# A change to a kernel

A Trainium2 kernel in raw Bass. Each change is traced through the code before it is run; then its result is given, and at the end why.

## The inputs

From the reference program:

~~~python
kernel_name = 'mk_early_fusion_d2_tok_img1024_r4_b6b0b3'
~~~

The reference program's inputs, by name, type and shape:

~~~text
x: float32 [32, 3, 96, 96]
txt: float32 [32, 32, 256]
L0_tok_ln1_g: float32 [768]
L0_tok_ln1_b: float32 [768]
L0_tok_W_proj: float32 [768, 256]
L0_tok_b_proj: float32 [256]
L0_tok_ln2_g: float32 [256]
L0_tok_ln2_b: float32 [256]
L0_tok_cls_token: float32 [1, 1, 256]
L0_tok_pos_emb: float32 [1, 37, 256]
L0_attn_w_qkv: float32 [256, 768]
L0_attn_w_proj: float32 [256, 256]
L0_attn_b_proj: float32 [256]
L0_ffn_Wr: float32 [256, 8]
L0_ffn_W1: float32 [8, 256, 1024]
L0_ffn_W2: float32 [8, 1024, 256]
L1_attn_weight: float32 [4096, 256]
L1_ffn_clip_x: float32 [1]
L1_ffn_clip_down: float32 [1]
L1_ffn_w_gate: float32 [704, 256]
L1_ffn_w_up: float32 [704, 256]
L1_ffn_w_down: float32 [256, 704]
~~~

## The kernel

This version passes the check below. Parts that the changes do not touch are left out, as marked.

~~~python
from contextlib import ExitStack
import concourse.bass as bass
from concourse import mybir
F32 = mybir.dt.float32
F32R = mybir.dt.float32r
BF16 = mybir.dt.bfloat16
I32 = mybir.dt.int32
U32 = mybir.dt.uint32
ALU = mybir.AluOpType
ACT = mybir.ActivationFunctionType
X = mybir.AxisListType.X
EPS = 1e-5
NB = 32
NPT = 36
NT = 69
D = 256
NH = 16
HD = D // NH
# ... lines 19 to 23 left out
NE = 8
CAP = NB * NT // NE
FF = 1024
CH = NH // 4
HALF = 8 * NT
# ... lines 29 to 33 left out
def clear(nc, used):
    with nc.Block() as block:
        @block.sync
        def _(sp):
            for s in used:
                sp.sem_clear(s)
def tokens(nc, k, ins):
    with ExitStack() as ctx:
        sb = lambda n, s, d=F32: ctx.enter_context(nc.sbuf_tensor(n, s, d))
        used = []
        sem = lambda n: used.append(ctx.enter_context(nc.semaphore(n))) or used[-1]
# ... lines 45 to 51 left out
        g2 = sb("tok_g2", [NPT, D])
        pos = sb("tok_pos", [NPT, D])
        b2 = sb("tok_b2", [NPT, D])
# ... lines 55 to 60 left out
        zt = sb("tok_zt", [128, 2, NB, NPT])
        st2 = sb("tok_st2", [NPT, NB, 6])
        mv2 = sb("tok_mv2", [NPT, NB, 2])
        rs2 = sb("tok_rs2", [NPT, NB])
        zn = [sb(f"tok_zn{i}", [NPT, 4, D]) for i in range(2)]
# ... lines 66 to 86 left out
        nmr = sb("tok_nmr", [NPT, NB])
# ... lines 88 to 91 left out
        block = ctx.enter_context(nc.Block())
        @block.sync
        def _(sp):
            for hh in range(SIDE):
                g, q = hh // 4, hh % 4
                src = ins["x"][:, :, PIX * hh:PIX * hh + PIX, :].rearrange("b c r w -> b c (r w)")
                dst = img[g][32 * q:32 * q + 32].rearrange("b (c r) w -> b c (r w)", c=3)
                sp.dma_start(dst, src).then_inc(s_img[g], 16)
            sp.dma_start(k.H[NPT + 1:NT, :, :], ins["txt"].rearrange("b s d -> s b d")).then_inc(s_txt, 16)
            attention_loads(sp, k, ins)
            sp.wait_ge(s_zero, 1)
            rows = k.xd.rearrange("(g p j) d -> g p (j d)", p=92, j=6)
            for g in range(NE * CAP // (92 * 6)):
                sp.dma_start(rows[g], zero[:]).then_inc(k.s_xd0, 16)
            k.xd0 = 16 * (NE * CAP // (92 * 6))
            sp.wait_ge(s_crow, 1)
            sp.dma_start(k.H[NPT:NPT + 1, :, :], cls[0:1, :].unsqueeze(1).broadcast_to([1, NB, D])).then_inc(s_cls, 16)
            sp.wait_ge(s_txt, 16)
            sp.wait_ge(s_cls, 16)
        @block.scalar
        def _(act):
# ... lines 113 to 118 left out
            act.dma_start(g2[:], row("L0_tok_ln2_g").broadcast_to([NPT, D])).then_inc(s_row, 16)
            act.dma_start(b2[:], row("L0_tok_ln2_b").broadcast_to([NPT, D])).then_inc(s_row, 16)
            act.dma_start(pos[:], ins["L0_tok_pos_emb"][0, 1:NPT + 1, :]).then_inc(s_row, 16)
# ... lines 122 to 140 left out
            for q in range(NB // 4):
# ... lines 142 to 144 left out
                for j in range(4):
                    b = 4 * q + j
                    i = act.activation(zn[q % 2][:, j, :], bk[2 * (q % 4) + j // 2][0:NPT, D * (j % 2):D * (j % 2) + D],
# ... lines 148 to 150 left out
        def _(pool):
            attention_zeros(pool, k)
            pool.memset(zero[:], 0.0).then_inc(s_zero, 1)
            for g in range(2):
                pool.wait_ge(s_mv, g + 1)
                pool.tensor_scalar(rs[g][:], mv[g][:, :, 1], EPS, None, ALU.add).then_inc(s_ve, 1)
                pool.wait_ge(s_ve, g + 1)
                pool.tensor_tensor(rs[g][:], rs[g][:], k.mhalf[0:size[g], 0:SIDE], ALU.pow).then_inc(s_rs, 1)
            def positions(q):
                pool.wait_ge(s_zg, q + 1)
                pool.tensor_tensor(k.H[0:NPT, 4 * q:4 * q + 4, :], zn[q % 2][:],
                                   pos[:].unsqueeze(1).broadcast_to([NPT, 4, D]), ALU.add).then_inc(s_pos, 1)
            for q in range(NB // 4):
                pool.wait_ge(s_mv2, q + 1)
                v = rs2[:, 4 * q:4 * q + 4]
                pool.tensor_scalar(v, mv2[:, 4 * q:4 * q + 4, 1], EPS, None, ALU.add).then_inc(s_ve2, 1)
                pool.wait_ge(s_ve2, q + 1)
                pool.tensor_tensor(v, v, k.mhalf[0:NPT, 0:4], ALU.pow).then_inc(s_rs2, 1)
                if q >= 2:
                    positions(q - 2)
            positions(NB // 4 - 2)
            positions(NB // 4 - 1)
        @block.vector
        def _(dve):
# ... lines 175 to 188 left out
            for w in range(SIDE):
                for g in range(2):
                    v = img[g][:, :, PIX * w:PIX * w + PIX]
                    o = xn[g][:, w, :].rearrange("p (r x) -> p r x", x=PIX)
                    i = dve.tensor_scalar(o, v, mv[g][:, w, 0:1], rs[g][:, w:w + 1], ALU.subtract, ALU.mult)
                i.then_inc(s_xn, 1)
            dve.wait_ge(s_col, 48)
            for w in range(3):
                for c in range(1, 6, 2):
# ... lines 198 to 200 left out
                    dve.tensor_scalar(xt[w % 2][:, c, :], bk[c % 2][:, 0:384],
                                      g1[:, c % 2, c // 2:c // 2 + 1], b1[:, c % 2, c // 2:c // 2 + 1],
                                      ALU.mult, ALU.add).then_inc(s_te[1], 1)
            def stats(q):
                dve.wait_ge(s_zt, q + 1)
                for j in range(4):
                    i = dve.bn_stats(st2[:, 4 * q + j, :],
                                     bk[2 * (q % 4) + j // 2][0:NPT, D * (j % 2):D * (j % 2) + D])
# ... lines 209 to 213 left out
            def gain(q):
                dve.wait_ge(s_zn, q + 1)
                z = zn[q % 2][:]
                dve.tensor_tensor(z, z, g2[:].unsqueeze(1).broadcast_to([NPT, 4, D]), ALU.mult).then_inc(s_zg, 1)
            stats(0)
            for q in range(NB // 4):
# ... lines 220 to 223 left out
                dve.scalar_tensor_tensor(nmr[:, v], mv2[:, v, 0], -1.0, rs2[:, v], ALU.mult, ALU.mult).then_inc(s_nmr, 1)
# ... lines 225 to 228 left out
        def _(pe):
# ... lines 230 to 252 left out
            for q in range(NB // 4):
                if q >= 4:
                    pe.wait_ge(s_zn, q - 3)
                for j in range(4):
                    for e in range(2):
                        o = D * (j % 2) + 128 * e
                        i = pe.transpose(bk[2 * (q % 4) + j // 2][0:NPT, o:o + 128], zt[:, e, 4 * q + j, :],
# ... lines 260 to 262 left out
def attention_tables(nc, k, ctx):
    sb = lambda n, s, d=F32: ctx.enter_context(nc.sbuf_tensor(n, s, d))
# ... lines 265 to 268 left out
    k.vp = [sb(f"at_vp{i}", [NT, 2, NH, HP]) for i in range(2)]
    k.s_at_w = k.sem("s_at_w")
    k.s_at_z = k.sem("s_at_pads_zeroed")
    k.AT_LOADS = 2 * 3 + NH + 2
# ... lines 273 to 276 left out
def attention_loads(sp, k, ins):
# ... lines 278 to 282 left out
    for j in range(2):
        sp.dma_start(k.bo[:, j, :], ins["L0_attn_b_proj"].rearrange("(a d) -> a d", a=1)
                     .broadcast_to([NT, D])).then_inc(k.s_at_w, 16)
# ... lines 286 to 291 left out
def attention(nc, k, ins):
    with ExitStack() as ctx:
        sb = lambda n, s, d=F32: ctx.enter_context(nc.sbuf_tensor(n, s, d))
        used = []
        sem = lambda n: used.append(ctx.enter_context(nc.semaphore(n))) or used[-1]
        two = lambda n, s, d=F32: [sb(f"{n}{i}", s, d) for i in range(2)]
        four = lambda n, s, d=F32: [sb(f"{n}{i}", s, d) for i in range(4)]
        H = k.H
# ... lines 300 to 304 left out
        qT = two("at_qT", [128, 2, W2T])
        kT = two("at_kT", [128, 2, W2T])
        kd = two("at_kd", [128, 2, 2, HALF])
# ... lines 308 to 317 left out
        s_kd = [sem(f"s_at_kd{j}") for j in range(2)]
        s_S, s_mx, s_sub, s_exp, s_sum, s_rc, s_nrm = (
            sem(f"s_at_{n}") for n in ("scores", "max", "sub", "exp", "sum", "recip", "norm"))
        s_T, s_te, s_PV, s_xa, s_xd, s_hb = (
            sem(f"s_at_{n}") for n in ("turned", "turned_sb", "pv", "out_by_act", "out_by_dve", "bias"))
        sc = k.ps[:, 0:2, :]
        tb = k.ps[:, 2:4, :]
        vb = k.ps[:, 4:6, :]
# ... lines 326 to 340 stand in the diff
            return i * 8 + (4 * q + u)
        def after(i, q):
            return (i, 1) if q == 0 else (i + 1, 0)
        def later(i, q, u, d):
            if u + d < 4:
                return i, q, u + d
            if isinstance(i, int) and 2 * i + q == LAST:
# ... lines 348 to 351 left out
        def drained(eng, u):
            eng.wait_ge(s_drained[u[0]], u[1] + 1)
# ... lines 354 to 356 left out
        def all_pairs(eng, pair):
# ... lines 358 to 362 left out
            pair(LAST // 2, 0, True, True, False)
            pair(LAST // 2, 1, False, True, False)
        block = ctx.enter_context(nc.Block())
        @block.tensor
        def _(pe):
# ... lines 368 to 370 left out
            def front(i, q, what, u):
                if what == HT:
# ... lines 373 to 379 left out
                elif what == V:
# ... lines 381 to 385 left out
                else:
                    b = fill(u)
                    for m in range(2):
                        for c in range(2):
                            x = pe.matmul(b[:, W2T * m:W2T * m + W2T],
                                          k.wqk[:, c, what - Q, 128 * m:128 * m + 128], hT[q][:, c, :],
                                          start=(c == 0), stop=(c == 1))
# ... lines 393 to 400 stand in the diff
                for c in range(2):
                    x = pe.matmul(sc[0:NT, c, 0:CW], qT[q][:, h, NT * j:NT * j + NT],
                                  kd[q][:, j, h, CW * c:CW * c + CW], start=True, stop=True)
                x.then_inc(s_S, 1)
# ... lines 405 to 435 left out
            def back(q, up, u):
                drained(pe, up)
# ... lines 438 to 443 left out
            def pair(i, q, nxt, prev, ln):
                ni, nq = after(i, q)
                bi, bq = before(i, q)
                for u in range(4):
                    turn(i, q, u)
# ... lines 449 to 462 stand in the diff
                        back(bq, use(i, q, PROJ), use(i, q, BACK))
# ... lines 464 to 469 stand in the diff
            drained(pe, use0(HT))
            for w in (Q, K, V):
                front(0, 0, w, use0(w))
            scores(0, 0, 0)
# ... lines 474 to 476 left out
            project(LAST // 2, 1, use(*end, PROJ))
            back(1, use(*end, PROJ), use(*end, BACK))
        @block.scalar
        def _(act):
            def copy(dst, src):
                return act.activation(dst, src, ACT.Copy)
            def to_sb(dst, u):
                b = filled(act, u)
                copy(dst[:].rearrange("p c t -> p (c t)"), b[:, 0:2 * W2T]).then_inc(s_drained[u[0]], 1)
# ... lines 486 to 498 left out
            def pair(i, q, nxt, prev, ln):
                ni, nq = after(i, q)
                bi, bq = before(i, q)
                for u in range(4):
# ... lines 503 to 517 stand in the diff
            exps(0, 0, 0)
            exps(0, 0, 1)
            all_pairs(act, pair)
            to_sb(pT[1], use(PAIRS // 2, 0, PROJ))
        @block.vector
        def _(dve):
# ... lines 524 to 534 left out
            def ln_apply(i, q):
                dve.wait_ge(s_rs, i * 2 + (q + 1))
                for j in range(2):
                    x = dve.tensor_scalar(hn[q][:, j, :], k.sample(i * 4 + (2 * q + j)), mv[q][:, j, 0:1],
                                          rs[q][:, j:j + 1], ALU.subtract, ALU.mult)
                x.then_inc(s_hn, 1)
            def less_max(i, q, u):
# ... lines 542 to 548 left out
                dve.tensor_tensor(e, s, m.unsqueeze(3).broadcast_to([NT, 2, 4, NT]), ALU.subtract).then_inc(s_sub, 1)
# ... lines 550 to 563 left out
            def v_pad(q, u):
                b = filled(dve, u)
                dve.tensor_copy(k.vp[q][:, :, :, 0:HD].rearrange("p j h e -> p (j h) e"),
                                b[0:NT, :].rearrange("p (g e) -> p g e", e=HD)).then_inc(s_drained[u[0]], 1)
# ... lines 568 to 571 left out
            def pair(i, q, nxt, prev, ln):
                ni, nq = after(i, q)
                bi, bq = before(i, q)
                for u in range(4):
                    n1, n2 = later(i, q, u, 1), later(i, q, u, 2)
                    if n1:
# ... lines 578 to 588 stand in the diff
                        ln_apply(i + 1, q)
            for q in range(2):
                ln_stats(0, q)
                ln_apply(0, q)
            v_pad(0, use0(V))
            less_max(0, 0, 0)
# ... lines 595 to 597 left out
            add_proj(LAST // 2, 1, use(PAIRS // 2, 0, BACK))
        @block.gpsimd
        def _(pool):
            def ln_rstd(i, q):
                pool.wait_ge(s_ve, i * 2 + (q + 1))
                pool.tensor_tensor(rs[q][:], rs[q][:], k.mhalf[0:NT, 0:2], ALU.pow).then_inc(s_rs, 1)
            def norm(i, q, u):
                pool.wait_ge(s_rc, unit(i, q, u) + 1)
# ... lines 606 to 618 stand in the diff
                pool.tensor_tensor(h, h, k.bo[:].rearrange("p j d -> p (j d)"), ALU.add).then_inc(s_hb, 1)
            def pair(i, q, nxt, prev, ln):
# ... lines 621 to 640 stand in the diff
    clear(nc, used)
def route(nc, k, ins):
    G = 4
    with ExitStack() as ctx:
        sb = lambda n, s, d=F32: ctx.enter_context(nc.sbuf_tensor(n, s, d))
        used = []
        sem = lambda n: used.append(ctx.enter_context(nc.semaphore(n))) or used[-1]
# ... lines 648 to 680 left out
        block = ctx.enter_context(nc.Block())
        @block.sync
        def _(sp):
            sp.dma_start(wr[:], ins["L0_ffn_Wr"].rearrange("(c p) e -> p c e", p=128)).then_inc(s_w, 16)
            weights.load(sp)
            for e in range(2):
                expert_weights(sp, k, ins, e, e)
            for q in range(2):
                sp.wait_ge(s_sc[q], 16 * G * GN // 2)
        @block.tensor
        def _(pe):
# ... lines 692 to 722 left out
        def _(act):
            def group(i, q):
                n = i * 2 + q
                act.wait_ge(s_T, n + 1)
                act.activation(xT[q][:], k.ps[:, 0:2, 0:G * NT], ACT.Copy).then_inc(s_xT, 1)
                act.wait_ge(s_dl, n + 1)
                act.activation(dl[q][:], dl[q][:], ACT.Exp).then_inc(s_e, 1)
            weights.sigmoid(act)
            for n in range(GN):
                group(n // 2, n % 2)
                if n == 2:
                    weights.rounded(act, 0)
                    weights.rounded(act, 1)
                if n == 3:
                    weights.rounded(act, 2)
                    weights.whole(act)
                if n == 4:
                    weights.turned(act, 0)
                if n == 5:
                    weights.turned(act, 1)
                if n == 6:
                    weights.turned_down(act)
        @block.gpsimd
        def _(pool):
# ... lines 747 to 765 left out
            pool.affine_select(out=tri[:], in_=tri[:], compare_op=ALU.not_equal, fill=1.0, base=-NPT,
                               pattern=[[0, NT]], channel_multiplier=1).then_inc(s_c, 1)
            pool.wait_ge(s_c, 4)
            pool.memset(tri[:, NPT:NPT + 1], 0.0).then_inc(s_c, 1)
            rstd(0, 0)
            rstd(0, 1)
            pool.wait_ge(k.s_xd0, k.xd0)
# ... lines 773 to 780 left out
        def _(dve):
# ... lines 782 to 792 left out
            def ln_apply(i, q):
# ... lines 794 to 796 left out
                for j in range(G):
                    x = dve.tensor_scalar(xm[q][:, j, :], k.sample(i * 8 + (4 * q + j)), mv[q][:, j, 0:1],
                                          rs[q][:, j:j + 1], ALU.subtract, ALU.mult)
                x.then_inc(s_x, 1)
            def route_group(i, q):
# ... lines 802 to 806 left out
                b4 = lambda v: v.unsqueeze(2).broadcast_to([NT, G, NE])
# ... lines 808 to 831 left out
                step(dve.tensor_tensor(own[:].rearrange("p g e -> p (g e)"),
                                       oh[q][:].rearrange("p g e -> p (g e)"),
                                       bk[4 + q][0:NT, 0:G * NE], ALU.mult))
                step(dve.tensor_reduce(rk[:], own[:], X, ALU.add))
                step(dve.tensor_scalar(kp[:], rk[:], float(CAP), None, ALU.is_lt))
                step(dve.scalar_tensor_tensor(ad[:], ix[:], float(CAP), rk[:], ALU.mult, ALU.add))
                step(dve.tensor_scalar(ad[:], ad[:], float(NE * CAP), None, ALU.subtract))
                step(dve.tensor_tensor(ad[:], ad[:], kp[:], ALU.mult))
# ... lines 840 to 848 left out
                step(dve.tensor_tensor(k.gate[:, bass.ds(i * 8 + 4 * q, G)], se[:], kp[:], ALU.mult))
# ... lines 850 to 869 left out
def expert_weights(sp, k, ins, e, q):
    pick = lambda n: ins[n][bass.ds(e, 1), :, :].rearrange("a r c -> (a r) c")
    sp.dma_start(k.w1[q][:], pick("L0_ffn_W1").rearrange("(c p) f -> p c f", p=128)).then_inc(k.s_w1[q], 16)
    sp.dma_start(k.w2[q][:], pick("L0_ffn_W2").rearrange("(f p) d -> p f d", p=128)).then_inc(k.s_w2[q], 16)
def experts(nc, k, ins):
    R, J = 92, 3
    NF = FF // 128
    with ExitStack() as ctx:
        sb = lambda n, s, d=F32: ctx.enter_context(nc.sbuf_tensor(n, s, d))
        sem = lambda n: ctx.enter_context(nc.semaphore(n))
# ... lines 880 to 892 left out
        s_out = [sem(f"s_ex_out{i}") for i in range(2)]
        bk = k.bank
        LAST = NE // 2 - 1
# ... lines 896 to 898 left out
        block = ctx.enter_context(nc.Block())
        @block.gpsimd
        def _(pool):
            tied_weights(nc, k, ins, pool, wst, s_win, s_whi, s_wlo)
        @block.sync
        def _(sp):
            def load(i, q):
                if not (isinstance(i, int) and i == 0):
                    sp.wait_ge(s_T, i * 2 + (q - 1))
                sp.dma_start(xe[q][:], pick(xd, i * 2 + q)).then_inc(s_xe[q], 16)
            def weights(i, q):
                sp.wait_ge(s_y, i * 2 + (q - 1))
                expert_weights(sp, k, ins, i * 2 + q, q)
            def store(i, q):
                sp.wait_ge(s_ye, i * 2 + (q + 1))
                sp.dma_start(pick(yd, i * 2 + q), ye[q][:]).then_inc(s_out[q], 16)
            load(0, 0)
            load(0, 1)
            with sp.Fori(1, NE // 2) as i:
                for q in range(2):
                    load(i, q)
                    weights(i, q)
                    store(i - 1, q)
            store(LAST, 0)
            store(LAST, 1)
            for q in range(2):
                sp.wait_ge(s_out[q], 16 * (NE // 2))
        @block.tensor
        def _(pe):
# ... lines 928 to 937 left out
            def expert(i, q, nxt, prev=True):
                n = i * 2 + q
                pe.wait_ge(s_xT, n + 1)
                pe.wait_ge(k.s_w1[q], i * 16 + 16)
                for f in range(NF):
                    if not (isinstance(i, int) and i == 0 and q == 0 and f < 2):
                        pe.wait_ge(s_hs[f % 2], n * (NF // 2) + f // 2)
                    for c in range(2):
                        x = pe.matmul(bk[2 + f % 2][:, 0:CAP], k.w1[q][:, c, 128 * f:128 * f + 128],
# ... lines 947 to 952 left out
                pe.wait_ge(k.s_w2[q], i * 16 + 16)
# ... lines 954 to 957 left out
                for c in range(2):
                    for f in range(NF):
                        x = pe.matmul(bk[4 + c][:, 0:CAP], k.w2[q][:, f, 128 * c:128 * c + 128], hid[q][:, f, :],
# ... lines 961 to 975 left out
            with pe.Fori(1, LAST) as i:
                expert(i, 0, True)
                expert(i, 1, True)
            expert(LAST, 0, True)
            expert(LAST, 1, False)
            back(LAST, 1)
        @block.scalar
        def _(act):
            def expert(i, q):
                n = i * 2 + q
                for f in range(0, NF, 2):
                    act.wait_ge(s_h, n * NF + f + 1)
                    act.activation(hid[q][:, f, :], bk[2][:, 0:CAP], ACT.Relu).then_inc(s_hs[0], 1)
                act.wait_ge(s_y, n + 1)
                act.activation(yT[q][:], k.ps[:, 4:6, 0:CAP], ACT.Copy).then_inc(s_yT, 1)
            with act.Fori(0, NE // 2) as i:
                expert(i, 0)
                expert(i, 1)
        @block.vector
        def _(dve):
# ... lines 996 to 998 left out
            def outputs(i, q):
                dve.wait_ge(s_B, i * 2 + (q + 1))
                if not (isinstance(i, int) and i == 0):
                    dve.wait_ge(s_out[q], i * 16)
# ... lines 1003 to 1016 left out
            with dve.Fori(1, LAST) as i:
                expert(i, 0, True)
                expert(i, 1, True)
            expert(LAST, 0, True)
            expert(LAST, 1, False)
            outputs(LAST, 1)
def tied_weights(nc, k, ins, pool, wst, s_in, s_hi, s_lo):
# ... lines 1024 to 1028 left out
    for g in range(4):
        flat = lambda t: t.rearrange("p h c e -> p (h c e)")
        hi, lo, src = flat(k.wlh[:, 4 * g:4 * g + 4]), flat(k.wll[:, 4 * g:4 * g + 4]), flat(wst[g % 2][:])
# ... lines 1032 to 1039 left out
def tied_attention(nc, k, ins):
    with ExitStack() as ctx:
        sb = lambda n, s, d=F32: ctx.enter_context(nc.sbuf_tensor(n, s, d))
        used = []
        sem = lambda n: used.append(ctx.enter_context(nc.semaphore(n))) or used[-1]
        two = lambda n, s, d=F32: [sb(f"{n}{i}", s, d) for i in range(2)]
        four = lambda n, s, d=F32: [sb(f"{n}{i}", s, d) for i in range(4)]
        yg = [two(f"ta_row{p}_", [NT, D]) for p in range(2)]
# ... lines 1048 to 1067 left out
        s_xh, s_xl, s_F, s_yT = (sem(f"s_ta_{n}") for n in ("xhi", "xlo", "front", "yT"))
# ... lines 1069 to 1084 left out
        QUADS = NB // 4
        LAST = QUADS - 1
        zero = lambda n: isinstance(n, int) and n == 0
        def later(Q, u, d):
            if u + d < 8:
                return Q, u + d
            if isinstance(Q, int) and Q == LAST:
# ... lines 1092 to 1095 left out
        def all_quads(eng, quad):
            quad(0, True, True)
            with eng.Fori(1, LAST) as Q:
                quad(Q, False, True)
            quad(LAST, False, False)
        block = ctx.enter_context(nc.Block())
        @block.tensor
        def _(pe):
            def front(Q, p):
                pe.wait_ge(s_xn, Q * 2 + (p + 1))
                for c in range(2):
                    for j in range(2):
                        o = W2T * c + NT * j
                        x = pe.transpose(vb[:, 1, o:o + NT], xn[p][:, j, 128 * c:128 * c + 128],
                                         k.ident[0:NT, 0:NT])
                x.then_inc(s_F, 1)
# ... lines 1112 to 1152 left out
            def times_w(Q, u, part):
# ... lines 1154 to 1158 left out
                for t in (range(3), range(3, 8))[part]:
                    c, h = t // 4, t % 4
                    w_hi = k.wlh[:, 4 * g + h, c, 128 * e:128 * e + 128]
                    w_lo = k.wll[:, 4 * g + h, c, 128 * e:128 * e + 128]
# ... lines 1163 to 1171 left out
            def quad(Q, first, nxt):
                for u in range(8):
# ... lines 1174 to 1183 left out
                    if fr:
                        front(Q + 1, u - 5)
# ... lines 1186 to 1210 left out
            pe.wait_ge(s_add, 2 * LAST + 1)
            back(LAST, 1)
        @block.scalar
        def _(act):
# ... lines 1215 to 1267 left out
        def _(dve):
# ... lines 1269 to 1337 left out
            def next_max(Q, p):
                m = Q * 2 + (p + 1)
                dve.wait_ge(s_rs2, m)
                for j in range(2):
                    b = Q * 4 + (2 * p + j)
                    x = dve.tensor_scalar(y2[:, j, :], k.sample(b), k.mv[:, bass.ds(b, 1), 0],
                                          k.rs[:, bass.ds(b, 1)], ALU.subtract, ALU.mult)
# ... lines 1345 to 1378 left out
            for p in range(2):
                add(LAST, p)
                next_stats(LAST, p)
                next_var(LAST, p)
            next_max(LAST, 0)
            dve.wait_ge(s_mx, 2 * LAST + 1)
            next_max(LAST, 1)
        @block.gpsimd
        def _(pool):
# ... lines 1388 to 1409 left out
            def diagonal(Q, u):
# ... lines 1411 to 1414 left out
                mask = k.mask[:, 4 * (g % 2):4 * (g % 2) + 4]
                pool.tensor_tensor(yd[u % 4][:].rearrange("p (j h t) -> p j h t", j=2, h=4),
                                   y.unsqueeze(2).broadcast_to([128, 2, 4, NT]),
                                   mask.unsqueeze(1).unsqueeze(3).broadcast_to([128, 2, 4, NT]),
                                   ALU.mult).then_inc(s_yd, 1)
            def norm(Q, u):
                pool.wait_ge(s_rc, unit(Q, u) + 1)
                e = eb[u % 4][:].rearrange("p (h t) -> p h t", h=8)
                pool.tensor_tensor(e, e, rc[u % 4][:].unsqueeze(2).broadcast_to([NT, 8, NT]),
                                   ALU.mult).then_inc(s_nrm, 1)
# ... lines 1425 to 1455 left out
            next_rstd(LAST, 0)
            next_rstd(LAST, 1)
# ... lines 1458 to 1475 left out
class MlpWeights:
    def __init__(self, nc, k, ins, ctx, sem):
        sb = lambda n, s, d=F32: ctx.enter_context(nc.sbuf_tensor(n, s, d))
        self.k, self.ins = k, ins
# ... lines 1480 to 1490 left out
    def load(self, sp):
# ... lines 1492 to 1498 left out
        for j, n in enumerate(("x", "down")):
            sp.dma_start(self.clip[:, j:j + 1], self.ins[f"L1_ffn_clip_{n}"].rearrange("(a b) -> a b", a=1)
                         .broadcast_to([128, 1])).then_inc(self.s_clip, 16)
# ... lines 1502 to 1507 left out
    def scales(self, dve):
# ... lines 1509 to 1514 left out
        for s in (k.sg, k.su, self.sd):
            x = dve.tensor_scalar(s[:], s[:], 1.0 / QMAX, None, ALU.mult)
# ... lines 1517 to 1551 left out
    def turn_down(self, pe):
# ... lines 1553 to 1561 left out
        for c in range(2):
            x = pe.matmul(k.bank[6][0:NT, 128 * c:128 * c + 128], self.sd[:, c:c + 1].broadcast_to([128, NT]),
# ... lines 1564 to 1579 left out
def mlp(nc, k, ins, out):
# ... lines 1581 to 1583 left out
    with ExitStack() as ctx:
        sb = lambda n, s, d=F32: ctx.enter_context(nc.sbuf_tensor(n, s, d))
        sem = lambda n: ctx.enter_context(nc.semaphore(n))
# ... lines 1587 to 1597 left out
        with ExitStack() as c2:
            s_g, s_gd, s_i = (sem(f"s_ml_{n}") for n in ("gmax", "over_partitions", "inverse"))
            with nc.Block() as block:
                @block.vector
                def _(dve):
                    dve.tensor_reduce(gmx[:], k.amx[:], X, ALU.max).then_inc(s_g, 1)
                    dve.wait_ge(s_gd, 1)
                    dve.scalar_tensor_tensor(sx[:], amax[:], 1.0 / QMAX, sig[:, 0:1], ALU.mult, ALU.mult).then_inc(s_g, 1)
                    dve.wait_ge(s_g, 2)
                    dve.reciprocal(ix[:], sx[:]).then_inc(s_i, 1)
                    dve.tensor_scalar(sg[:], sg[:], sx[:, 0:1], None, ALU.mult)
                    dve.tensor_scalar(su[:], su[:], sx[:, 0:1], None, ALU.mult)
                    dve.wait_ge(s_i, 1)
                    dve.tensor_scalar(k.rs[:], k.rs[:], ix[0:NT, 0:1], None, ALU.mult)
                @block.gpsimd
                def _(pool):
                    pool.wait_ge(s_g, 1)
                    pool.partition_all_reduce(amax[:], gmx[:], 128, bass.bass_isa.ReduceOp.max).then_inc(s_gd, 1)
        with ExitStack() as c2:
            xq = [c2.enter_context(nc.sbuf_tensor(f"ml_xq{i}", [NT, G, D], F32)) for i in range(2)]
            xb = [c2.enter_context(nc.sbuf_tensor(f"ml_xb{i}", [NT, G, D], BF16)) for i in range(2)]
            xT = [c2.enter_context(nc.sbuf_tensor(f"ml_xT{i}", [128, 2, GT], BF16)) for i in range(2)]
            gt = [c2.enter_context(nc.sbuf_tensor(f"ml_gt{i}", [128, GT], F32)) for i in range(2)]
            magic = c2.enter_context(nc.sbuf_tensor("ml_magic", [128, 2], F32))
# ... lines 1622 to 1624 left out
            with nc.Block() as block:
                @block.gpsimd
                def _(pool):
                    pool.memset(hmx[:], 0.0).then_inc(s_z, 1)
                    pool.memset(hh[:, MI - 1, :], 0.0).then_inc(s_z, 1)
                    pool.memset(magic[:, 0:1], ROUND).then_inc(s_z, 1)
                    pool.memset(magic[:, 1:2], -ROUND).then_inc(s_z, 1)
                    pool.wait_ge(s_g, 1)
                    pool.partition_all_reduce(amax[:], gmx[:], 128, bass.bass_isa.ReduceOp.max).then_inc(s_gd, 1)
                @block.tensor
                def _(pe):
# ... lines 1636 to 1674 left out
                def _(act):
# ... lines 1676 to 1721 left out
                def _(dve):
                    def scaled(i, q):
                        if not (isinstance(i, int) and i == 0):
                            dve.wait_ge(s_xb, i * 2 + (q - 1))
                        for j in range(G):
                            b = i * (2 * G) + (q * G + j)
                            x = dve.tensor_scalar(xq[q][:, j, :], k.sample(b), k.mv[:, bass.ds(b, 1), 0],
                                                  k.rs[:, bass.ds(b, 1)], ALU.subtract, ALU.mult)
# ... lines 1730 to 1739 left out
                    def group(i, q, nxt):
                        n = i * 2 + q
                        for m in range(MI):
# ... lines 1743 to 1749 left out
                            dve.scalar_tensor_tensor(h, bk[4 + m % 2][0:p, 0:GT], su[0:p, m:m + 1],
                                                     gt[m % 2][0:p, :], ALU.mult, ALU.mult).then_inc(s_h, 1)
# ... lines 1752 to 1766 left out
                    dve.scalar_tensor_tensor(sh[:], amax[:], 1.0 / QMAX, sig[:, 1:2], ALU.mult, ALU.mult).then_inc(s_g, 1)
                    dve.wait_ge(s_g, 2)
                    dve.reciprocal(ih[:], sh[:])
                    dve.tensor_scalar(srow[:], srow[:], sh[0:NT, 0:1], None, ALU.mult)
        with ExitStack() as c2:
            hq = [c2.enter_context(nc.sbuf_tensor(f"ml_hq{i}", [128, MI, GT], F32)) for i in range(2)]
            hb = [c2.enter_context(nc.sbuf_tensor(f"ml_hb{i}", [128, MI, G, NT + 1], BF16)) for i in range(2)]
            dn = [c2.enter_context(nc.sbuf_tensor(f"ml_dn{i}", [NT, G, D], F32)) for i in range(2)]
            magic = c2.enter_context(nc.sbuf_tensor("ml_magic2", [128, 1], F32))
            s_z, s_q1, s_q2, s_hb, s_D, s_dn, s_res = (
                sem(f"s_md_{n}") for n in ("zero", "q1", "q2", "hb", "down", "scaled", "residual"))
            s_out = sem("s_out")
            with nc.Block() as block:
                @block.sync
                def _(sp):
                    with sp.Fori(0, GN) as g:
                        sp.wait_ge(s_res, g + 1)
                        for a, b, c in ((0, NPT, 1), (NPT, NPT + 1, 0), (NPT + 1, NT, NPT + 1)):
                            sp.dma_start(out[bass.ds(g * G, G), c:c + b - a, :].rearrange("b s d -> s b d"),
                                         k.H[a:b, bass.ds(g * G, G), :]).then_inc(s_out, 16)
                    sp.wait_ge(s_out, 48 * GN)
                @block.gpsimd
                def _(pool):
                    pool.memset(magic[:], -ROUND).then_inc(s_z, 1)
                    with pool.Fori(0, GN // 2) as i:
                        for q in range(2):
                            pool.wait_ge(s_dn, i * (2 * G) + (q * G + G))
                            h = k.samples(i * (2 * G) + q * G, G)
                            pool.tensor_tensor(h, h, dn[q][:].rearrange("p j d -> p (j d)"), ALU.add).then_inc(s_res, 1)
                @block.vector
                def _(dve):
                    def scaled(i, q):
# ... lines 1799 to 1802 left out
                        dve.tensor_scalar(hq[q][:], h, ih[:, 0:1], QMAX, ALU.mult, ALU.min).then_inc(s_q1, 1)
# ... lines 1804 to 1806 left out
                    def group(i, q, nxt):
# ... lines 1808 to 1811 left out
                        for j in range(G):
                            dve.wait_ge(s_D, i * (2 * G) + (q * G + j + 1))
                            dve.tensor_tensor(dn[q][:, j, :], bk[j % 4][0:NT, 0:D], srow[:], ALU.mult).then_inc(s_dn, 1)
# ... lines 1815 to 1823 left out
                def _(act):
                    act.wait_ge(s_z, 1)
                    def whole(i, q):
                        n = i * 2 + q
                        act.wait_ge(s_q2, n + 1)
                        if not (isinstance(i, int) and i == 0):
                            act.wait_ge(s_D, i * (2 * G) + (q * G - G))
                        act.activation(hb[q][:, :, :, 0:NT].rearrange("p m j t -> p (m j) t"),
                                       hq[q][:].rearrange("p m (j t) -> p (m j) t", j=G), ACT.Identity,
                                       bias=magic[:, 0:1]).then_inc(s_hb, 1)
                    whole(0, 0)
                    whole(0, 1)
                    with act.Fori(1, GN // 2) as i:
                        whole(i, 0)
                        whole(i, 1)
                @block.tensor
                def _(pe):
                    def group(i, q):
                        pe.wait_ge(s_hb, i * 2 + (q + 1))
                        for j in range(G):
                            if not (isinstance(i, int) and i == 0 and q == 0):
                                pe.wait_ge(s_dn, i * (2 * G) + (q * G + j - G + 1))
                            for m in range(MI):
                                p = PART[m]
                                x = pe.matmul(bk[j % 4][0:NT, 0:D], hb[q][0:p, m, j, 0:NT], wdT[0:p, m, :],
                                              start=(m == 0), stop=(m == MI - 1))
                            x.then_inc(s_D, 1)
                    group(0, 0)
                    group(0, 1)
# ... lines 1853 to 1859 stand in the diff
        k = Shared()
        k.ps = ctx.enter_context(nc.psum_tensor("ps", [128, 8, 512], F32))
        k.bank = [k.ps[:, b, :] for b in range(8)]
        k.H = sb("H", [NT, NB, D])
        k.sample = lambda b: k.H[:, bass.ds(b, 1), :].rearrange("p a d -> p (a d)")
        k.samples = lambda b, n: k.H[:, bass.ds(b, n), :].rearrange("p a d -> p (a d)")
        k.ident = sb("ident", [128, 128])
        k.mhalf = sb("minus_half", [128, 8])
        k.mask = sb("head_mask", [128, 8])
        k.sem = sem
# ... lines 1870 to 1874 left out
        k.xd = nc.dram_tensor("expert_rows", (NE * CAP, D), F32).ap()
        k.yd = nc.dram_tensor("expert_outputs", (NE * CAP, D), F32).ap()
        k.s_xd0 = sem("s_table_zeroed")
        mlp_tables(nc, k, sb, sem)
# ... lines 1879 to 1903 stand in the diff
    with nc.Block() as block:
        @block.gpsimd
        def _(pool):
            pool.memset(k.mhalf[:], -0.5)
            pool.memset(k.mask[:], 1.0).then_inc(s_mask, 1)
            pool.wait_ge(s_mask, 1)
            pool.affine_select(out=k.mask[:], in_=k.mask[:], compare_op=ALU.is_ge, fill=0.0, base=0,
                               pattern=[[-HD, 8]], channel_multiplier=1).then_inc(s_mask, 1)
            pool.wait_ge(s_mask, 2)
            pool.affine_select(out=k.mask[:], in_=k.mask[:], compare_op=ALU.is_ge, fill=0.0, base=HD - 1,
                               pattern=[[HD, 8]], channel_multiplier=-1)
            pool.memset(k.ident[:], 0.0).then_inc(s_zero, 1)
# ... lines 1916 to 1935 stand in the diff
    from concourse import mybir as _mybir
    from concourse.bass_utils import run_bass_kernel_spmd as _run
    nc = _bacc.Bacc("TRN2", target_bir_lowering=False, num_devices=1)
    arrays, args = {}, {}
    for name in _INS:
        a = _np.ascontiguousarray(inputs[name])
# ... lines 1942 to 1947 stand in the diff
~~~

## The check

Each version is built for the chip and then run in the instruction-level simulator with its race detector on. The run must end, and the outputs must be finite and agree with the reference within bounds. A version can fail by a data race, a semaphore race, a deadlock, NaN or inf, wrong values, a read of memory that it has not written, or a refusal by the build. The simulator fills memory that was never written with NaN and refuses most reads of bytes that still belong to an earlier tile.

## Change 1, to the kernel above

~~~diff
--- before.py
+++ after.py
@@ -326,15 +326,16 @@
         mb = [k.bank[6], k.bank[7]]
         LAST = PAIRS - 1
         HT, Q, K, V, PROJ, BACK = range(6)
+        NTH = {HT: 0, K: 1, PROJ: 2, Q: 0, V: 1, BACK: 2}
         def use(i, q, what):
-            b, idx = what % 2, what // 2
+            b = what % 2
             if isinstance(i, int) and i == 0 and q == 0:
-                return b, 2 + idx
+                return b, 2 + NTH[what]
             if isinstance(i, int) and 2 * i + q == LAST:
-                return b, 3 * LAST + 1 + idx - 2
+                return b, 3 * LAST + 1
             if isinstance(i, int) and 2 * i + q == PAIRS:
-                return b, 3 * LAST + 2 + idx - 2
-            return b, i * 6 + (3 * q + 1 + idx)
+                return b, 3 * LAST + 2
+            return b, i * 6 + (3 * q + 1 + NTH[what])
         def use0(what):
             return what % 2, what // 2
         def unit(i, q, u):
@@ -393,8 +394,7 @@
                 x.then_inc(s_full[u[0]], 1)
             def scores(i, q, u):
                 j, h = u // 2, u % 2
-                if h == 0:
-                    pe.wait_ge(s_kd[j], i * 2 + (q + 1))
+                pe.wait_ge(s_kd[j], i * 4 + (2 * q + h + 1))
                 n = unit(i, q, u)
                 if not (isinstance(n, int) and n == 0):
                     pe.wait_ge(s_sub, n)
@@ -449,14 +449,12 @@
                     if nxt and u == 0:
                         front(ni, nq, HT, use(i, q, HT))
                     n2 = later(i, q, u, 2)
+                    if nxt and u == 2:
+                        drained(pe, use(i, q, Q))
                     if n2:
                         scores(*n2)
-                    if nxt and u == 0:
-                        drained(pe, use(i, q, HT))
+                    if nxt and u == 1:
                         front(ni, nq, Q, use(i, q, Q))
-                        front(ni, nq, K, use(i, q, K))
-                    if nxt and u == 1:
-                        front(ni, nq, V, use(i, q, V))
                     if prev and u == 2:
                         project(bi, bq, use(i, q, PROJ))
                     if prev and u == 3:
@@ -464,6 +462,11 @@
                     if u == 0:
                         drained(pe, use0(V) if isinstance(i, int) and (i, q) == (0, 0) else use(*before(i, q), V))
                     weigh(i, q, u)
+                    if nxt and u == 0:
+                        drained(pe, use(i, q, HT))
+                        front(ni, nq, K, use(i, q, K))
+                    if nxt and u == 1:
+                        front(ni, nq, V, use(i, q, V))
             pe.wait_ge(k.s_at_w, 16 * k.AT_LOADS)
             pe.wait_ge(k.s_at_z, 3)
             front(0, 0, HT, use0(HT))
@@ -503,15 +506,16 @@
                     turned(i, q, u)
                     if nxt and u == 0:
                         to_sb(hT[nq], use(i, q, HT))
+                    if nxt and u == 1:
                         to_sb(qT[nq], use(i, q, Q))
                     n2 = later(i, q, u, 2)
                     if n2:
                         exps(*n2)
-                    if nxt and u == 0:
-                        to_sb(kT[nq], use(i, q, K))
                     if prev and u == 2:
                         to_sb(pT[bq], use(i, q, PROJ))
                     out_heads(i, q, u)
+                    if nxt and u == 0:
+                        to_sb(kT[nq], use(i, q, K))
             to_sb(hT[0], use0(HT))
             to_sb(qT[0], use0(Q))
             to_sb(kT[0], use0(K))
@@ -578,11 +582,11 @@
                         sums(*n1)
                     if n2:
                         less_max(*n2)
-                    if nxt and u == 1:
-                        v_pad(nq, use(i, q, V))
                     out_heads(i, q, u)
                     if prev and u == 3:
                         add_proj(bi, bq, use(i, q, BACK))
+                    if nxt and u == 1:
+                        v_pad(nq, use(i, q, V))
                     if ln and u == 0:
                         ln_stats(i + 1, q)
                     if ln and u == 2:
@@ -606,13 +610,11 @@
                 e = eb[u][:].rearrange("p (h t) -> p h t", h=8)
                 pool.tensor_tensor(e, e, rc[u][:].unsqueeze(2).broadcast_to([NT, 8, NT]),
                                    ALU.mult).then_inc(s_nrm, 1)
-            def k_diag(i, q, j, u):
+            def k_diag(i, q, j, m, u):
                 drained(pool, u)
-                for m in range(2):
-                    x = pool.tensor_tensor(kd[q][:, j, m, :].rearrange("p (h t) -> p h t", h=8),
-                                           kT[q][:, m, NT * j:NT * j + NT].unsqueeze(1).broadcast_to([128, 8, NT]),
-                                           k.mask[:].unsqueeze(2).broadcast_to([128, 8, NT]), ALU.mult)
-                x.then_inc(s_kd[j], 1)
+                pool.tensor_tensor(kd[q][:, j, m, :].rearrange("p (h t) -> p h t", h=8),
+                                   kT[q][:, m, NT * j:NT * j + NT].unsqueeze(1).broadcast_to([128, 8, NT]),
+                                   k.mask[:].unsqueeze(2).broadcast_to([128, 8, NT]), ALU.mult).then_inc(s_kd[j], 1)
             def bias(i, q, u):
                 drained(pool, u)
                 h = k.samples(i * 4 + 2 * q, 2)
@@ -621,20 +623,24 @@
                 ni, nq = after(i, q)
                 for u in range(4):
                     n1 = later(i, q, u, 1)
+                    if nxt and u == 1:
+                        k_diag(ni, nq, 0, 0, use(i, q, K))
                     if n1:
                         norm(*n1)
-                    if nxt and u == 0:
-                        k_diag(ni, nq, 0, use(i, q, K))
-                    if nxt and u == 1:
-                        k_diag(ni, nq, 1, use(i, q, K))
+                    if nxt and u == 2:
+                        k_diag(ni, nq, 0, 1, use(i, q, K))
+                        k_diag(ni, nq, 1, 0, use(i, q, K))
+                    if nxt and u == 3:
+                        k_diag(ni, nq, 1, 1, use(i, q, K))
                     if ln and u == 1:
                         ln_rstd(i + 1, q)
                     if prev and u == 3:
                         bias(*before(i, q), use(i, q, BACK))
             for q in range(2):
                 ln_rstd(0, q)
-            k_diag(0, 0, 0, use0(K))
-            k_diag(0, 0, 1, use0(K))
+            for j in range(2):
+                for m in range(2):
+                    k_diag(0, 0, j, m, use0(K))
             norm(0, 0, 0)
             all_pairs(pool, pair)
             bias(LAST // 2, 1, use(PAIRS // 2, 0, BACK))
@@ -1853,7 +1859,7 @@
                     with pe.Fori(1, GN // 2) as i:
                         group(i, 0)
                         group(i, 1)
-def build(nc, ins, out, stages):
+def build(nc, ins, out):
     with ExitStack() as ctx:
         sb = lambda n, s, d=F32: ctx.enter_context(nc.sbuf_tensor(n, s, d))
         sem = lambda n: ctx.enter_context(nc.semaphore(n))
@@ -1879,25 +1885,20 @@
         attn = ExitStack()
         attention_tables(nc, k, attn)
         tokens(nc, k, ins)
-        if stages > 1:
-            attention(nc, k, ins)
+        attention(nc, k, ins)
         attn.close()
-        if stages > 2:
-            with ExitStack() as tied:
-                k.wlh = tied.enter_context(nc.sbuf_tensor("tied_w_hi", [128, NH, 2, D], F32R))
-                k.wll = tied.enter_context(nc.sbuf_tensor("tied_w_lo", [128, NH, 2, D], F32R))
-                with ExitStack() as moe:
-                    k.w1 = [moe.enter_context(nc.sbuf_tensor(f"w1_{q}", [128, 2, FF], F32)) for q in range(2)]
-                    k.w2 = [moe.enter_context(nc.sbuf_tensor(f"w2_{q}", [128, FF // 128, D], F32)) for q in range(2)]
-                    k.s_w1 = [sem(f"s_w1_{q}") for q in range(2)]
-                    k.s_w2 = [sem(f"s_w2_{q}") for q in range(2)]
-                    route(nc, k, ins)
-                    experts(nc, k, ins)
-                tied_attention(nc, k, ins)
-        if stages > 4:
-            mlp(nc, k, ins, out)
-            return
-        dump(nc, k, out, sem)
+        with ExitStack() as tied:
+            k.wlh = tied.enter_context(nc.sbuf_tensor("tied_w_hi", [128, NH, 2, D], F32R))
+            k.wll = tied.enter_context(nc.sbuf_tensor("tied_w_lo", [128, NH, 2, D], F32R))
+            with ExitStack() as moe:
+                k.w1 = [moe.enter_context(nc.sbuf_tensor(f"w1_{q}", [128, 2, FF], F32)) for q in range(2)]
+                k.w2 = [moe.enter_context(nc.sbuf_tensor(f"w2_{q}", [128, FF // 128, D], F32)) for q in range(2)]
+                k.s_w1 = [sem(f"s_w1_{q}") for q in range(2)]
+                k.s_w2 = [sem(f"s_w2_{q}") for q in range(2)]
+                route(nc, k, ins)
+                experts(nc, k, ins)
+            tied_attention(nc, k, ins)
+        mlp(nc, k, ins, out)
 def constants(nc, k, sem):
     s_zero = sem("s_ident_zeroed")
     s_mask = sem("s_mask_step")
@@ -1916,20 +1917,10 @@
             pool.wait_ge(s_zero, 1)
             pool.affine_select(out=k.ident[:], in_=k.ident[:], compare_op=ALU.not_equal, fill=1.0, base=0,
                                pattern=[[-1, 128]], channel_multiplier=1).then_inc(k.s_go, 1)
-def dump(nc, k, out, sem):
-    s_out = sem("s_out")
-    with nc.Block() as block:
-        @block.sync
-        def _(sp):
-            for a, b, c in ((0, NPT, 1), (NPT, NPT + 1, 0), (NPT + 1, NT, NPT + 1)):
-                sp.dma_start(out[:, c:c + b - a, :].rearrange("b s d -> s b d"), k.H[a:b, :, :]).then_inc(s_out, 16)
-            sp.wait_ge(k.s_xd0, k.xd0)
-            sp.wait_ge(s_out, 48)
 _INS = ["x", "txt", "L0_tok_ln1_g", "L0_tok_ln1_b", "L0_tok_W_proj", "L0_tok_b_proj", "L0_tok_ln2_g", "L0_tok_ln2_b",
         "L0_tok_cls_token", "L0_tok_pos_emb", "L0_attn_w_qkv", "L0_attn_w_proj", "L0_attn_b_proj", "L0_ffn_Wr",
         "L0_ffn_W1", "L0_ffn_W2", "L1_attn_weight", "L1_ffn_clip_x", "L1_ffn_clip_down", "L1_ffn_w_gate",
         "L1_ffn_w_up", "L1_ffn_w_down"]
-STAGES = 9
 def kernel(**inputs):
     import numpy as _np
     import concourse.bacc as _bacc
@@ -1942,6 +1933,6 @@
         arrays[f"in_{name}"] = a
         args[name] = nc.dram_tensor(f"in_{name}", a.shape, _mybir.dt.from_np(a.dtype), kind="ExternalInput").ap()
     out = nc.dram_tensor("out_0", (NB, NT, D), F32, kind="ExternalOutput").ap()
-    build(nc, args, out, STAGES)
+    build(nc, args, out)
     r = _run(nc, [arrays], core_ids=[0])
     return r.results[0]["out_0"]
~~~

### Trace

1. Hunks in the diff's order.
   - `use`: `idx = what // 2` becomes the table `NTH`; it gives fill numbers for `mb[0]` (bank 6) and `mb[1]` (bank 7), which index `s_full` and `s_drained`.
   - `scores`: a wait on `s_kd[j]` for every unit, with value `i * 4 + (2 * q + h + 1)`.
   - PE `pair`: Q moves to u = 1, K to after `weigh` at u = 0, V to after `weigh` at u = 1; a new `drained(pe, use(i, q, Q))` at u = 2.
   - ACT `pair`: the `qT` copy moves to u = 1, the `kT` copy to after `out_heads` at u = 0.
   - DVE `pair`: `v_pad` moves after `out_heads`.
   - Pool: `k_diag` does one m per call, with an increment each; calls are spread over u = 1, 2, 2, 3; the prologue makes four.
   - `build`, `dump`, `STAGES`: the stage switch goes.

2. Fill numbers. `what % 2` puts HT=0, K=2, PROJ=4 on bank 6 and Q=1, V=3, BACK=5 on bank 7. `NTH` gives 0, 1, 2 in each, equal to `what // 2`. The last cases used only PROJ and BACK, for which `idx - 2` was 0, so `3 * LAST + 1` and `3 * LAST + 2` are the old values. Trips on bank 6: the prologue has HT 0, K 1. Pair (0,0) has HT 2, K 3; step 4 relies on it having no PROJ, which fits the numbers, since pair (0,1) then starts at 0 + 3 + 1 = 4: HT 4, K 5, PROJ 6. A middle pair (3,0) has 19, 20, 21. The pair before the last has 3·(LAST−1)+3 = 3·LAST for PROJ, and the last one 3·LAST+1. The numbers are dense and unchanged.

3. Does the PE still issue fills in numbered order after the moves? Bank 6: HT before `scores` at u = 0, K after `weigh` at u = 0, PROJ at u = 2. Bank 7: Q at u = 1, V after `weigh` at u = 1, BACK at u = 3. Both orders match `NTH`. The drainers follow them: ACT takes HT, K, PROJ on bank 6; on bank 7 ACT takes Q, then DVE takes V and BACK. The bodies of `fill` and `filled` lie in omitted, unchanged lines; their use with consecutive numbers implies that fill n waits for drain n−1.

4. Can `s_drained[1]`, raised by both ACT and DVE, let a wait pass on the wrong increment? V's fill follows Q's drain and BACK's fill follows V's, so the increments form a chain. The wait on Q's number is therefore met only with Q's copy finished. `bias` waits on BACK's number at u = 3 and a later Q can only raise the count further. No ambiguity.

5. `s_kd` counts. In the prologue, `for j ... for m ... k_diag(0, 0, j, m, use0(K))` takes each `s_kd[j]` to 2. `scores(0,0,0)` waits for 1, `scores(0,0,1)` for 2, units 2 and 3 the same on `s_kd[1]`. Pair (0,1) waits for 3 and 4; pair (3,0) for 13 and 14; in general 2n+1 and 2n+2 for pair n. Pool calls for the next pair are (0,0) at u = 1, (0,1) then (1,0) at u = 2, (1,1) at u = 3: m=0 precedes m=1 for each j. `scores` reads `kd[q][:, j, h, ...]`, so h matches m. Could m=1 finish ahead of m=0? The Trainium skill's GPSIMD page has each core start the next instruction after its own share of this one, and an instruction complete only when all eight are done, so the count climbs in order.

6. Is `qT` ready when read? Formerly the `qT` copy preceded the `kT` copy on ACT, so `s_kd` covered it. Now K comes first. The first reader of the next pair's `qT` is `scores(*n2)` at u = 2, and immediately before it stands `drained(pe, use(i, q, Q))`. In the prologue ACT still runs `to_sb(qT[0], ...)` before `to_sb(kT[0], ...)`, and `k_diag` waits on K, so the old chain holds there.

7. Is `hT` ready for K and Q? K has `drained(pe, use(i, q, HT))` directly before it at u = 0; Q and V come later on the same queue. Overwriting `hT[nq]` needs HT filled, and that PE work is after the earlier pair's V matmul. The skill's TensorE page states that MATMULs start and complete in program order.

8. Write-after-read for the other buffers, in pair n filling slots of n+1, parity shared with n−1.
   - `kT[nq]`: last read by `k_diag` of pair n−1. Every `scores` of n−1 waited on its own `s_kd` value, through 2(n−1)+2 on both j, and the K matmul of pair n follows them on the PE; ACT waits for that matmul.
   - `kd[nq]`: last read by `scores(n−1, 3)`, ahead of K's matmul, hence ahead of K's drain on which `k_diag` waits.
   - `qT[nq]`: same readers, ahead of Q's matmul.
   - `vp[nq]`: last read by `weigh(n−1, 3)`, ahead of V's matmul; read next by `weigh` of n+1 after the unchanged `drained(... V)` at u = 0.
   All close.

9. Is there a cycle among the queues? At u = 0: PE runs turn, HT, scores(n,2), weigh, then waits for HT's copy. ACT copies HT before `exps` and `out_heads`, and copies K after `out_heads(0)`; `weigh(0)` needs the turned copy issued earlier on ACT and V from the previous pair. HT's fill needs the previous PROJ drained, which ACT did at the previous u = 2.
   At u = 1: PE needs norm(1), which Pool issues at u = 0. PE then does scores(n,3), Q, weigh(1), V. ACT does turned(1), Q's copy, then exps(n,3). DVE does less_max(n,3) before out_heads and `v_pad`, so exps is not held by V. Scores(n,3) needs less_max(n,2), from u = 0. Pool's `k_diag(0,0)` waits on K's copy at ACT's u = 0, then does norm(2), then `ln_rstd`; DVE's `ln_apply` is at u = 2, after it.

10. Continuing at u = 2: PE's turn needs norm(2), present; scores(n+1,0) needs the first `k_diag`, issued at Pool's u = 1, and Q's copy from ACT's u = 1. PROJ's fill needs K drained, from ACT's u = 0; ACT's PROJ copy is before `out_heads(2)`, as the project call is before `weigh(2)`. Pool's norm(3) precedes its two diagonals, so turn(3) is not delayed by a circular wait.
   At u = 3: scores(n+1,1) needs `s_kd[0]` = 2n+4, from Pool's u = 2. Pool's norm(n+1,0) needs exps(n+1,0), from ACT's u = 2, and DVE's sums at u = 3. `k_diag(1,1)` follows it; scores(n+1,3) needs it only at the next pair's u = 1. BACK's fill needs `v_pad` at DVE's u = 1. No wait points back to itself.

11. Last trips: with `nxt` False in the last pair, no HT, Q, K, V or diagonal is issued, and `later` past the last unit has its own branch. The closing PROJ and BACK use 3·LAST+2, following 3·LAST+1. The semaphores in `used` are cleared by `clear(nc, used)` after the block as before.

12. PSUM and legality. Bank 6 and bank 7 writes remain behind the previous drain by step 3, and sc, tb, vb keep their waits. `k_diag` has the same SBUF operands, one m at a time. Pool does not touch PSUM. No tensor grows.

13. Stage removal. `STAGES = 9` took every `stages >` branch and returned after `mlp`, so the unconditional path is the same sequence. The removed `dump` was never reached; the zeroing DMA is still waited for by `pool.wait_ge(k.s_xd0, k.xd0)` in `route`. Both signature and call lost `stages` together.

14. Weighing: no fault is found. The riskiest new access is the PE read of the next pair's `qT` now that its copy trails `kT`; `drained(pe, use(i, q, Q))` at u = 2 orders it. The split diagonal counts agree at the first, middle and last trips. Remaining doubt lies in the omitted bodies of `turn`, `weigh` and `fill`, which are not altered. The forecast is a pass.

Verdict before the run: it passes the check (chance of passing: 93 in 100).

### Result

The version passed the check.

## Why change 1 passed

A near version failed with a data race:

~~~text
RaceCondition: Single-core race (core 0)
READ(at_qT1) without proper synchronization with prior op WRITE(at_qT1) which is Activation instruction #76, but this READ is only synchronized with Activation instructions through #74.
Prior Instruction I-1518 : ACT Activation wait:S[s_at_bank_full1]>=3 out=[dt.float32@at_qT1_set:[[276, 128], [1, 276]]] in=[dt.float32@ps_set+3584:[[4096, 128], [1, 276]], 0, 1, 0] func=ActivationFunctionType.Copy  update:S[s_at_bank_drained1]++1
[cut]
~~~

From that version to this one (the hunks that bear on the fault; 10 others are left out):

~~~diff
--- before.py
+++ after.py
@@ -451,4 +450,6 @@
                         front(ni, nq, HT, use(i, q, HT))
                     n2 = later(i, q, u, 2)
+                    if nxt and u == 2:
+                        drained(pe, use(i, q, Q))
                     if n2:
                         scores(*n2)
@@ -465,5 +466,5 @@
                         drained(pe, use(i, q, HT))
                         front(ni, nq, K, use(i, q, K))
-                    if nxt and u == 3:
+                    if nxt and u == 1:
                         front(ni, nq, V, use(i, q, V))
             pe.wait_ge(k.s_at_w, 16 * k.AT_LOADS)
@@ -506,9 +507,9 @@
                     if nxt and u == 0:
                         to_sb(hT[nq], use(i, q, HT))
+                    if nxt and u == 1:
+                        to_sb(qT[nq], use(i, q, Q))
                     n2 = later(i, q, u, 2)
                     if n2:
                         exps(*n2)
-                    if nxt and u == 1:
-                        to_sb(qT[nq], use(i, q, Q))
                     if prev and u == 2:
                         to_sb(pT[bq], use(i, q, PROJ))
~~~

The place most likely to break was the Tensor read of the next pair's `qT`. In the kernel before the change, ACT ran `to_sb(qT[nq], ...)` before `to_sb(kT[nq], ...)`, so the wait on `s_kd` covered both copies. Now K is copied at u = 0 and Q at u = 1, and `s_kd` covers only K. The passing version has `drained(pe, use(i, q, Q))` before `scores(*n2)` at u = 2.

The near version lacked that line. Its message names a READ of `at_qT1` ordered only "through #74" against Activation #76, which waits `s_at_bank_full1` >= 3 and reads from element 3584 = 7 · 512, bank 7. `use(0, 0, Q)` is (1, 2), so this is the copy of Q for pair (0, 1). The reader is likely `scores` for that pair's first unit.

The near version also filled V only at u = 3. At u = 1, V's fill of bank 7 probably waits for Q's drain too, but the body of `fill` is left out. Which of the two would suffice alone was not run. Moving Q's copy ahead of `exps` shortens the wait but orders nothing for Tensor.

The rule, from the message and the code: a semaphore wait covers none of the producer's instructions after the one that signalled.

On a chip. No chip run of this version is shown, and a pass in the simulator leaves that open.

The trace in hindsight. Step 6 decided it: it saw that `s_kd` no longer covers `qT` and named the `drained` line that does.

One cross-reference in step 2 is false: "step 4 relies on it having no PROJ". Step 4 treats `s_drained[1]`, bank 7, with Q, V and BACK; PROJ is on bank 6. The numbers recount: 19, 20, 21 for (3, 0), 3·LAST before the last pair, 13 and 14 on `s_kd`, 2n+4 at u = 3.

Steps 3 and 12 rested on the left-out bodies of `fill` and `filled`, and on unprinted waits for `tb` and `vb` (Tensor's wait before it refills `sc`, `pe.wait_ge(s_sub, n)`, is printed); steps 9 and 10 on those of `turn`, `weigh`, `exps` and `sums`. The pass settles these for the simulator.

To carry over. When two copies on one engine are reordered, check each reader that relied on the later copy's signal to cover the earlier one, and find the wait that now covers its own copy.
